# A change to a kernel

A Trainium2 kernel in Tile. Each change is traced through the code before it is run; then its result is given, and at the end why.

## The kernel

This version passes the check below.

~~~python
from contextlib import ExitStack
import concourse.bass as bass
import concourse.tile as tile
from concourse import mybir
from concourse.masks import make_identity
from concourse._compat import with_exitstack
F32 = mybir.dt.float32
BF16 = mybir.dt.bfloat16
F16 = mybir.dt.float16
AF = mybir.ActivationFunctionType
ALU = mybir.AluOpType
AX = mybir.AxisListType
LN_EPS = 1e-5
ATT_EPS = 1e-6
MIN_SCALE = 1e-12
BLK = 16
F16_EXPONENT = 0x7C00
DOWN = 1.0 - 3 * 2.0**-24
@with_exitstack
def kernel_body(
    ctx: ExitStack,
    tc: tile.TileContext,
    x: bass.AP,
    wq: bass.AP,
    bq: bass.AP,
    wk: bass.AP,
    bk: bass.AP,
    wv: bass.AP,
    bv: bass.AP,
    gamma: bass.AP,
    w_gate: bass.AP,
    w_up: bass.AP,
    w_down: bass.AP,
    out: bass.AP,
):
    nc = tc.nc
    B, C, L = x.shape
    FF = w_gate.shape[0]
    P = 128
    T = 2
    GT = T * P
    NG = C // GT
    N = B * NG
    KC = L // P
    NB = FF // 64
    HF = T * FF
    NIC = HF // P
    CB = P // BLK
    NS = NIC + T * L // P
    I32 = mybir.dt.int32
    U16 = mybir.dt.uint16
    ctx.enter_context(tc.manual_schedule())
    const = ctx.enter_context(tc.tile_pool(name="const", bufs=1))
    small = ctx.enter_context(tc.tile_pool(name="small", bufs=3))
    tok = ctx.enter_context(tc.tile_pool(name="tok", bufs=1))
    alg = ctx.enter_context(tc.tile_pool(name="alg", bufs=1))
    ps_tp = ctx.enter_context(tc.tile_pool(name="ps_tp", bufs=2, space=bass.MemoryType.PSUM))
    ps_gu = ctx.enter_context(tc.tile_pool(name="ps_gu", bufs=2, space=bass.MemoryType.PSUM))
    ps_od = ctx.enter_context(tc.tile_pool(name="ps_od", bufs=2, space=bass.MemoryType.PSUM))
    dram = ctx.enter_context(tc.tile_pool(name="dram", bufs=2, space=bass.MemoryType.DRAM))
    ps_at = ctx.enter_context(tc.tile_pool(name="ps_at", bufs=1, space=bass.MemoryType.PSUM))
    ps_gr = ctx.enter_context(tc.tile_pool(name="ps_gr", bufs=1, space=bass.MemoryType.PSUM))
    def group_of(t: bass.AP, n: int) -> bass.AP:
        b, g = divmod(n, NG)
        return t[b, g * GT : (g + 1) * GT, :].rearrange("(p t) d -> p t d", t=T)
    x_sb = {}
    def load_x(n: int):
        if n < N:
            xt = tok.tile([P, T, L], F32, tag="x", name=f"x_{n}", bufs=6)
            nc.sync.dma_start(xt, group_of(x, n))
            x_sb[n] = xt
    x_last = {}
    def reload_x(n: int):
        if 0 <= n < N:
            x_last[n] = tok.tile([P, T, L], F32, tag="xl", name=f"xl_{n}", bufs=3)
            nc.sync.dma_start(x_last[n], group_of(x, n))
    chunks = [(j0, min(4, NB - j0)) for j0 in range(0, NB, 4)]
    wgu_n = []
    load_x(0)
    for j0, nb in chunks:
        if j0 == 8:
            load_x(1)
        w = tok.tile([P, HF], F32, tag="h", name=f"wgu_n{j0}", bufs=3)
        rows = slice(j0 * 64, (j0 + nb) * 64)
        for p0, part, queue in ((0, w_gate, nc.scalar), (64, w_up, nc.sync)):
            queue.dma_start(
                w[p0 : p0 + 64, 0 : nb * L].rearrange("p (j k) -> p j k", k=L),
                part[rows, :].rearrange("(j p) k -> p j k", p=64),
            )
        wgu_n.append(w)
    load_x(2)
    wqk_n = const.tile([P, 2, KC, L], F32, tag="wqk_n", name="wqk_n")
    nc.sync.dma_start(wqk_n[:, 0], wq.rearrange("(t p) k -> p t k", p=P))
    nc.sync.dma_start(wqk_n[:, 1], wk.rearrange("(t p) k -> p t k", p=P))
    load_x(3)
    wv_sb = const.tile([P, KC, L + 2], F32, tag="wv", name="wv_sb")
    for i in range(2):
        o = i * (P + 1)
        nc.sync.dma_start(
            wv_sb[:, :, o : o + P], wv[:, i * P : (i + 1) * P].rearrange("(t p) k -> p t k", p=P)
        )
    bqk_col = const.tile([P, 2 * KC], F32, tag="bqk", name="bqk_col")
    nc.sync.dma_start(bqk_col[:, 0:KC], bq.rearrange("(c p) -> p c", p=P))
    nc.sync.dma_start(bqk_col[:, KC:], bk.rearrange("(c p) -> p c", p=P))
    nc.sync.dma_start(wv_sb[:, :, P], bv.rearrange("(c p) -> p c", p=P))
    gam = const.tile([P, 1], F32, tag="gam", name="gam")
    nc.sync.dma_start(gam, gamma.partition_broadcast(P))
    load_x(4)
    load_x(5)
    ident = const.tile([P, P], F32, tag="ident", name="ident")
    make_identity(nc, ident)
    ones = const.tile([P, P], F32, tag="ones", name="ones")
    nc.gpsimd.memset(ones, 1.0)
    nc.gpsimd.memset(wv_sb[:, :, L + 1 : L + 2], 1.0)
    xns = []
    for i in range(5):
        xn = const.tile([P, T, L + 1], F32, tag=f"xn{i}", name=f"xn{i}")
        nc.gpsimd.memset(xn[:, :, L : L + 1], 1.0)
        xns.append(xn)
    nc.scalar.activation(small.tile([P, 1], F32, tag="warm", name="warm"), ones[:, 0:1], AF.Silu)
    def largest(sc: bass.AP, src: bass.AP):
        nc.vector.tensor_reduce(
            sc, src.rearrange("p a (n k) -> p a n k", k=BLK), AX.X, ALU.max, apply_absolute_value=True
        )
    def inverse(sc: bass.AP, nm: str, turned=None) -> bass.AP:
        n = sc.shape[1]
        tag = "invw" if turned is None else "inv"
        inv = small.tile([P, NS * CB], F32, tag=tag, name=f"inv_{nm}", bufs=2)[:, 0:n]
        nc.vector.tensor_scalar(sc, sc, 1.0 / 6.0, MIN_SCALE, ALU.mult, ALU.max)
        if turned is None:
            nc.vector.reciprocal(inv, sc)
        else:
            nc.vector.reciprocal(inv.rearrange("p (g b) -> p g b", b=CB), turned)
        return inv
    def over(src: bass.AP, inv: bass.AP, F: int, kind: str, nm: str, sc=None):
        a = src.shape[1]
        most = T * L if kind == "x" else HF
        tag, bufs = {"x": ("yx", 2), "h": ("yh", 1), "w": ("hqt", 2)}[kind]
        y = tok.tile([P, most], F32, tag=tag, name=f"y_{nm}", bufs=bufs)[:, 0:F]
        nc.vector.scalar_tensor_tensor(
            y.rearrange("p (a n k) -> p a n k", a=a, k=BLK),
            src.rearrange("p a (n k) -> p a n k", k=BLK),
            DOWN,
            inv.rearrange("p (a n) -> p a n", a=a).unsqueeze(3).to_broadcast([P, a, F // a // BLK, BLK]),
            ALU.mult,
            ALU.mult,
        )
        return sc, y, F, kind, nm
    def scaled(src: bass.AP, F: int, kind: str, nm: str, multiplier=nc.vector):
        n, a = F // BLK, src.shape[1]
        most = T * L if kind == "x" else HF
        sc = small.tile([P, most // BLK], F32, tag="scx" if kind == "x" else "sch", name=f"sc_{nm}")[:, 0:n]
        largest(sc, src)
        inv = inverse(sc, nm)
        if multiplier is nc.vector:
            return over(src, inv, F, kind, nm, sc)
        nc.vector.tensor_scalar(inv, inv, DOWN, None, ALU.mult)
        y = tok.tile([P, most], F32, tag="hqt", name=f"y_{nm}", bufs=2)[:, 0:F]
        multiplier.tensor_tensor(
            y.rearrange("p (a n k) -> p a n k", a=a, k=BLK),
            src.rearrange("p a (n k) -> p a n k", k=BLK),
            inv.rearrange("p (a n) -> p a n", a=a).unsqueeze(3).to_broadcast([P, a, n // a, BLK]),
            ALU.mult,
        )
        return sc, y, F, kind, nm
    def short(state):
        sc, y, F, kind, nm = state
        most = T * L if kind == "x" else HF
        t = tok.tile([P, most], F16, tag="tx" if kind == "x" else "th", name=f"t_{nm}", bufs=2)[:, 0:F]
        upper = y.bitcast(BF16).rearrange("p (f two) -> p f two", two=2)[:, :, 1]
        nc.scalar.activation(t, upper, AF.Copy, scale=1.0 + 2.0**-9)
        return t
    def on_grid(state, t):
        sc, y, F, kind, nm = state
        most = T * L if kind == "x" else HF
        m = tok.tile([P, most], BF16, tag="mx" if kind == "x" else "mh", name=f"m_{nm}")[:, 0:F]
        nc.vector.tensor_scalar(m.bitcast(U16), t.bitcast(U16), F16_EXPONENT, None, ALU.bitwise_and)
        nc.vector.tensor_scalar(m, m.bitcast(F16), 1.0, 96.0, ALU.max, ALU.mult)
        q = t.bitcast(BF16)
        nc.vector.tensor_tensor(q, m, t, ALU.add)
        nc.vector.tensor_tensor(q, q, m, ALU.subtract)
        return q
    def rounded(state, t, multiplier=nc.vector) -> bass.AP:
        sc, y, F, kind, nm = state
        q = on_grid(state, t)
        multiplier.tensor_tensor(
            y.rearrange("p (n k) -> p n k", k=BLK),
            q.rearrange("p (n k) -> p n k", k=BLK),
            sc.unsqueeze(2).to_broadcast([P, F // BLK, BLK]),
            ALU.mult,
        )
        return y
    def inv_sqrt(dst: bass.AP, v: bass.AP, nm: str):
        first = inv_sqrt_first(v, nm)
        inv_sqrt_steps(dst, v, *first)
    def inv_sqrt_first(v: bass.AP, nm: str):
        shape = list(v.shape)
        y = small.tile(shape, F32, tag=f"isq_y{shape}", name=f"isq_y_{nm}")
        r = small.tile(shape, F32, tag=f"isq_r{shape}", name=f"isq_r_{nm}")
        nc.vector.tensor_scalar(y.bitcast(I32), v.bitcast(I32), 1, None, ALU.logical_shift_right)
        nc.vector.tensor_scalar(
            y.bitcast(I32), y.bitcast(I32), -1.0, float(0x5F3759DF), ALU.mult, ALU.add
        )
        return y, r
    def inv_sqrt_steps(dst: bass.AP, v: bass.AP, y: bass.AP, r: bass.AP):
        for i in range(3):
            nc.gpsimd.tensor_tensor(r, y, y, ALU.mult)
            nc.gpsimd.tensor_tensor(r, r, v, ALU.mult)
            nc.gpsimd.tensor_scalar(r, r, -0.5, 1.5, ALU.mult, ALU.add)
            nc.gpsimd.tensor_tensor(y if i < 2 else dst, y, r, ALU.mult)
    stats, xnt, xqt, hs, gates = {}, {}, {}, {}, {}
    grams, whole, ready = {}, {}, {}
    def statistics(*ns: int):
        ns = [n for n in ns if n < N]
        if not ns:
            return
        K = T * len(ns)
        mv = small.tile([P, 3 * T, 2], F32, tag="mv", name=f"mv_{ns[0]}")[:, 0:K, :]
        st = small.tile([P, 3 * T, 6], F32, tag="bn", name=f"bn_{ns[0]}", bufs=2)[:, 0:K, :]
        for i, n in enumerate(ns):
            for t in range(T):
                nc.vector.bn_stats(st[:, i * T + t, :], x_sb[n][:, t, :])
        for i in range(K):
            nc.vector.bn_aggr(mv[:, i, :], st[:, i, :])
        ve = small.tile([P, 3 * T], F32, tag="ve", name=f"ve_{ns[0]}", bufs=2)[:, 0:K]
        nc.vector.tensor_scalar(ve, mv[:, :, 1], LN_EPS, None, ALU.add)
        return ns, mv, ve, inv_sqrt_first(ve, f"ln{ns[0]}")
    def deviations(state):
        if state is None:
            return
        ns, mv, ve, first = state
        K = T * len(ns)
        rstd = small.tile([P, 3 * T], F32, tag="rstd", name=f"rstd_{ns[0]}")[:, 0:K]
        inv_sqrt_steps(rstd, ve, *first)
        for i, n in enumerate(ns):
            part = slice(i * T, (i + 1) * T)
            stats[n] = mv[:, part, :], rstd[:, part]
    def normalize(n: int):
        if n >= N:
            return
        mv, rstd = stats.pop(n)
        for t in range(T):
            nc.vector.tensor_scalar(
                xns[n % len(xns)][:, t, 0:L],
                x_sb[n][:, t, :],
                mv[:, t, 0:1],
                rstd[:, t : t + 1],
                ALU.subtract,
                ALU.mult,
            )
    def evict(dst: bass.AP, src: bass.AP):
        nc.scalar.copy(dst, src)
    def gram_step(n: int):
        if n >= N:
            return
        b, g = divmod(n, NG)
        if g == 0:
            grams[b] = ps_gr.tile([P, 512], F32, tag="gram", name=f"gram_{b}")
        xn = xns[n % len(xns)]
        for t in range(T):
            for c, o in ((0, 0), (1, L + 1)):
                nc.tensor.matmul(
                    grams[b][:, o : o + L + 1 - c * P],
                    xn[:, t, c * P : (c + 1) * P],
                    xn[:, t, c * P : L + 1],
                    start=(g == 0 and t == 0 and c == 0),
                    stop=(g == NG - 1 and t == T - 1),
                    skip_group_check=True,
                )
    def turn_xn(n: int):
        if n >= N:
            return
        xn = xns[n % len(xns)]
        tp = ps_tp.tile([P, 512], F32, tag="tp", name=f"tp_xn{n}")
        for c in range(KC):
            for t in range(T):
                o = c * GT + t * P
                nc.tensor.transpose(tp[:, o : o + P], xn[:, t, c * P : (c + 1) * P], ident)
        xt = tok.tile([P, KC, GT], F32, tag="xnt", name=f"xnt_{n}", bufs=11)
        evict(xt.rearrange("p c t -> p (c t)"), tp)
        xnt[n] = xt
    def tokens(n: int) -> bass.AP:
        return xns[n % len(xns)][:, :, 0:L]
    def scale_x(n: int):
        return scaled(tokens(n), T * L, "x", f"x{n}")
    def xqt_tile(n: int):
        xqt[n] = tok.tile([P, T, KC, P], F32, tag="xqt", name=f"xqt_{n}", bufs=2)
        return xqt[n].rearrange("p t c k -> p (t c k)")
    def turn_xq(n: int, xq: bass.AP):
        tp = ps_tp.tile([P, 512], F32, tag="tp", name=f"tp_xq{n}")
        for o in range(0, T * L, P):
            nc.tensor.transpose(tp[:, o : o + P], xq[:, o : o + P], ident)
        evict(xqt_tile(n), tp)
    scales, spread_sc, turned = {}, {}, {}
    def scale_h(n: int, m: int = N):
        ng = NS if m < N else NIC
        scales[n] = small.tile([P, NS * CB], F32, tag="scs", name=f"scs_{n}", bufs=2)[:, 0 : ng * CB]
        sc = scales[n].rearrange("p (b g) -> p g b", b=CB)
        src = hs.pop(n).rearrange("p (t f) -> p t f", t=T)
        largest(sc[:, 0:NIC, :], src)
        if m < N:
            largest(sc[:, NIC:, :], tokens(m))
        inv = inverse(scales[n], f"h{n}", sc)
        inv_x[n] = inv[:, NIC * CB :]
        return over(src, inv[:, 0 : NIC * CB], HF, "h", f"h{n}")
    inv_x = {}
    def scale_x_of(n: int, h: int):
        return over(tokens(n), inv_x.pop(h), T * L, "x", f"x{n}")
    def turn_scales(key):
        sc = scales.pop(key)
        n = sc.shape[1]
        tp = ps_tp.tile([P, 512], F32, tag="tp", name=f"tp_sc{key}")
        nc.tensor.transpose(tp[0:n, 0:P], sc, ident)
        st = small.tile([P, P], F32, tag="sct", name=f"sct_{key}", bufs=2)
        evict(st[0:n, :], tp[0:n, 0:P])
        there = dram.tile([NS * CB, P], F32, tag="there", name=f"there_{key}")
        nc.sync.dma_start(there[0:n, :], st[0:n, :])
        se = tok.tile([P, NS * P], F32, tag="se", name=f"se_{key}", bufs=2)[:, 0 : n * BLK]
        nc.sync.dma_start(
            se,
            there[0:n, :]
            .rearrange("(b g) t -> b (g t)", b=CB)
            .unsqueeze(1)
            .to_broadcast([CB, BLK, n * BLK]),
        )
        se = se.rearrange("p (g t) -> p g t", t=P)
        spread_sc[key] = se
    def turn_q(kind: str, n: int, q: bass.AP):
        F = q.shape[1]
        qt = tok.tile([P, F // P, P], BF16, tag=f"qt{kind}", name=f"qt_{kind}{n}", bufs=2 if kind == "h" else 1)
        nc.sync.dma_start_transpose(qt, q)
        turned[kind, n] = qt
    def rescale_x(n: int, key: int):
        nc.vector.tensor_tensor(
            xqt_tile(n),
            turned.pop(("x", n)).rearrange("p g t -> p (g t)"),
            spread_sc[key][:, NIC:, :].rearrange("p g t -> p (g t)"),
            ALU.mult,
        )
    def rescale_h(n: int):
        ht = tok.tile([P, HF], F32, tag="hqt", name=f"hqt_{n}", bufs=2)
        hqt[n] = ht.rearrange("p (g t) -> p g t", t=P)
        nc.vector.tensor_tensor(
            ht,
            turned.pop(("h", n)).rearrange("p g t -> p (g t)"),
            spread_sc[n][:, 0:NIC, :].rearrange("p g t -> p (g t)"),
            ALU.mult,
        )
    def gate_up(n: int, t: int, j0: int, nb: int):
        if n not in hs:
            hs[n] = tok.tile([P, HF], F32, tag="h", name=f"h_{n}", bufs=3)
        gu = ps_gu.tile([P, 512], F32, tag="gu", name=f"gu_{n}_{t}_{j0}")
        for c in range(KC):
            nc.tensor.matmul(
                gu[:, : nb * P],
                xqt[n][:, t, c, :],
                wgu[:, c, j0 * P : (j0 + nb) * P],
                start=(c == 0),
                stop=(c == KC - 1),
            )
        pair = gu[:, : nb * P].rearrange("p (j s f) -> p j s f", s=2, f=64)
        si = tok.tile([P, 4, 64], F32, tag="si", name=f"si_{n}_{t}_{j0}", bufs=3)
        nc.scalar.activation(si[:, :nb, :], pair[:, :, 0, :], AF.Silu)
        up = tok.tile([P, 4, 64], F32, tag="up", name=f"up_{n}_{t}_{j0}", bufs=3)
        nc.scalar.copy(up[:, :nb, :], pair[:, :, 1, :])
        o = t * FF + j0 * 64
        nc.gpsimd.tensor_tensor(
            hs[n][:, o : o + nb * 64],
            si[:, :nb, :].rearrange("p j f -> p (j f)"),
            up[:, :nb, :].rearrange("p j f -> p (j f)"),
            ALU.mult,
        )
    hqt = {}
    def down(n: int):
        od = ps_od.tile([P, T, L], F32, tag="od", name=f"dn_{n}")
        half = NIC // T
        for t in range(T):
            for i in range(half + 1):
                nc.tensor.matmul(
                    od[:, t, :],
                    hqt[n][:, t * half + i, :],
                    wdt[:, t * (half + 1) + i, :],
                    start=(i == 0),
                    stop=(i == half),
                )
        hqt.pop(n)
        return od
    def gate_of(n: int, od):
        gate = tok.tile([P, T, L], F32, tag="gate", name=f"gate_{n}", bufs=7)
        nc.scalar.activation(gate, od, AF.Silu)
        gates[n] = gate
    zero = alg.tile([P, 512], BF16, tag="zero", name="zero")
    nc.gpsimd.memset(zero, 0.0)
    def open_bank(pool, tag: str):
        od = pool.tile([P, 512], F32, tag=tag, name=f"zero_{tag}")
        nc.tensor.matmul(od, zero[:, 0:P], zero, start=True, stop=True)
    def preset(n: int, pool=ps_at, tag: str = "at"):
        m_b = whole[n // NG][1]
        ready[n] = pool.tile([P, T, L], F32, tag=tag, name=f"at_{n}")
        nc.scalar.copy(ready[n], m_b.unsqueeze(1).to_broadcast([P, T, L]))
    def attend(n: int):
        M = whole[n // NG][0]
        xt = xnt.pop(n)
        for t in range(T):
            for c in range(KC):
                nc.tensor.matmul(
                    ready[n][:, t, :],
                    xt[:, c, t * P : (t + 1) * P],
                    M[:, c, :],
                    start=False,
                    stop=(c == KC - 1),
                    skip_group_check=True,
                )
    def gated(n: int, od):
        nc.vector.tensor_tensor(gates[n], gates[n], od, ALU.mult)
    def finish(n: int, adder):
        if n < 0:
            return
        gate = gates.pop(n)
        adder.tensor_tensor(gate, gate, x_last.pop(n), ALU.add)
        to_store.append((n, gate))
    to_store = []
    def store():
        while to_store:
            n, gate = to_store.pop()
            nc.sync.dma_start(group_of(out, n), gate)
    def spread_rows(dst: bass.AP, t: bass.AP, nm: str):
        ps = ps_tp.tile([P, 512], F32, tag="tp", name=f"pb_{nm}")
        for c in range(KC):
            nc.tensor.transpose(
                ps[:, c * P : (c + 1) * P], t[:, c : c + 1].to_broadcast([P, P]), ident
            )
        evict(dst, ps[:, 0:L])
    def attention(b: int):
        gram = grams[b]
        S = alg.tile([P, KC, L + 1], F32, tag="S", name=f"S_{b}")
        evict(S[:, 0, :], gram[:, 0 : L + 1])
        evict(S[:, 1, P : L + 1], gram[:, L + 1 : L + 2 + P])
        yield
        yield
        ps = ps_tp.tile([P, 512], F32, tag="tp", name=f"pS_{b}")
        nc.tensor.transpose(ps[:, 0:P], S[:, 0, P:L], ident)
        evict(S[:, 1, 0:P], ps[:, 0:P])
        u_b = alg.tile([P, L], F32, tag="row", name=f"ub_{b}", bufs=3)
        spread_rows(u_b, S[:, :, L], f"u{b}")
        yield
        n2 = small.tile([P, 2 * KC], F32, tag="n2", name=f"n2_{b}", bufs=1)
        ru = small.tile([P, 2 * KC], F32, tag="ru", name=f"ru_{b}", bufs=1)
        Q = alg.tile([P, KC, L], F32, tag="Q", name=f"Q_{b}")
        yield
        yield
        xs = []
        for i, (pool, tag) in enumerate(
            ((ps_od, "od"), (ps_tp, "tp"), (ps_tp, "tp"), (ps_od, "od"))
        ):
            ps = pool.tile([P, 512], F32, tag=tag, name=f"px_{b}_{i}")
            for k in range(KC):
                nc.tensor.matmul(
                    ps[:, 0 : L + 1],
                    wqkt[:, k, i * P : (i + 1) * P],
                    S[:, k, :],
                    start=(k == 0),
                    stop=(k == KC - 1),
                )
            xs.append(ps)
        yield
        yield
        yield
        for i, ps in enumerate(xs):
            s, t = divmod(i, KC)
            prod = alg.tile([P, L], F32, tag="prod", name=f"prod_{b}_{i}")
            nc.vector.scalar_tensor_tensor(
                prod,
                ps[:, 0:L],
                1.0,
                wqk_n[:, s, t, :],
                ALU.mult,
                ALU.mult,
                accum_out=n2[:, i : i + 1],
            )
            nc.vector.tensor_copy(ru[:, i : i + 1], ps[:, L : L + 1])
            if s == 0:
                nc.vector.scalar_tensor_tensor(
                    Q[:, t, :], u_b, bqk_col[:, i : i + 1], ps[:, 0:L], ALU.mult, ALU.add
                )
        yield
        r = small.tile([P, 2 * KC], F32, tag="r", name=f"r_{b}", bufs=1)
        nc.vector.tensor_tensor(r, ru, nb_col, ALU.add)
        nc.vector.tensor_tensor(ru, ru, r, ALU.add)
        nc.vector.tensor_tensor(ru, ru, bqk_col, ALU.mult)
        nc.vector.tensor_tensor(n2, n2, ru, ALU.add)
        inv = small.tile([P, 2 * KC], F32, tag="invn", name=f"inv_{b}", bufs=1)
        inv_sqrt(inv, n2, f"n{b}")
        nc.gpsimd.tensor_tensor(r, r, inv, ALU.mult)
        yield
        yield
        yield
        yield
        for t in range(KC):
            nc.vector.tensor_scalar(Q[:, t, :], Q[:, t, :], inv[:, t : t + 1], None, ALU.mult)
        yield
        ps = ps_tp.tile([P, KC, L], F32, tag="tp", name=f"pq_{b}")
        for k in range(KC):
            for t in range(KC):
                nc.tensor.transpose(
                    ps[:, k, t * P : (t + 1) * P], Q[:, t, k * P : (k + 1) * P], ident
                )
        R = alg.tile([P, KC, L], F32, tag="R", name=f"R_{b}")
        evict(R, ps)
        yield
        yield
        r_b = alg.tile([P, L], F32, tag="row", name=f"rb_{b}", bufs=3)
        spread_rows(r_b, r[:, 0:KC], f"r{b}")
        ps = ps_od.tile([P, KC, L], F32, tag="od", name=f"pa_{b}")
        for c in range(KC):
            j = slice(L + c * P, L + (c + 1) * P)
            for k in range(KC):
                nc.tensor.matmul(
                    ps[:, c, :], wqkt[:, k, j], R[:, k, :], start=(k == 0), stop=(k == KC - 1)
                )
        yield
        yield
        yield
        G1 = alg.tile([P, KC, L], F32, tag="G1", name=f"G1_{b}")
        for c in range(KC):
            i = KC + c
            nc.vector.scalar_tensor_tensor(
                G1[:, c, :], r_b, bqk_col[:, i : i + 1], ps[:, c, :], ALU.mult, ALU.add
            )
            nc.vector.tensor_scalar(
                G1[:, c, :], G1[:, c, :], inv[:, i : i + 1], 1.0, ALU.mult, ALU.add
            )
        pts = []
        for t in range(KC):
            ps = ps_tp.tile([P, 512], F32, tag="tp", name=f"pm_{b}_{t}")
            for k in range(KC):
                nc.tensor.matmul(
                    ps[:, 0 : L + 2],
                    G1[:, k, t * P : (t + 1) * P],
                    wv_sb[:, k, :],
                    start=(k == 0),
                    stop=(k == KC - 1),
                )
            pts.append(ps)
        yield
        yield
        yield
        tg = small.tile([P, KC], F32, tag="tg", name=f"tg_{b}", bufs=1)
        for t, ps in enumerate(pts):
            nc.vector.scalar_tensor_tensor(
                tg[:, t : t + 1], r[:, t : t + 1], ATT_EPS, ps[:, L + 1 : L + 2], ALU.mult, ALU.add
            )
        nc.vector.reciprocal(tg, tg)
        nc.vector.tensor_scalar(tg, tg, gam, None, ALU.mult)
        MT = alg.tile([P, KC, L + 1], F32, tag="MT", name=f"MT_{b}")
        for t, ps in enumerate(pts):
            d = slice(t * (P + 1), t * (P + 1) + P)
            rest = slice(0, P + 1) if t else slice(P, L + 1)
            nc.vector.scalar_tensor_tensor(
                MT[:, t, d], ps[:, d], tg[:, t : t + 1], ident, ALU.mult, ALU.add
            )
            nc.vector.tensor_scalar(MT[:, t, rest], ps[:, rest], tg[:, t : t + 1], None, ALU.mult)
        yield
        ps = ps_tp.tile([P, KC, L], F32, tag="tp", name=f"pM_{b}")
        for k in range(KC):
            o = k * (P + 1)
            for t in range(KC):
                nc.tensor.transpose(ps[:, k, t * P : (t + 1) * P], MT[:, t, o : o + P], ident)
        M = alg.tile([P, KC, L], F32, tag="M", name=f"M_{b}", bufs=2)
        evict(M, ps)
        m_b = alg.tile([P, L], F32, tag="mrow", name=f"mb_{b}", bufs=2)
        spread_rows(m_b, MT[:, :, P], f"m{b}")
        whole[b] = M, m_b
    wgu = const.tile([P, KC, NB * P], F32, tag="wgu", name="wgu")
    def scale_gu(i: int, multiplier):
        nb = chunks[i][1]
        return scaled(wgu_n[i][:, 0 : nb * L].unsqueeze(1), nb * L, "w", f"gu{i}", multiplier)
    def turn_gu(i: int, wz):
        j0, nb = chunks[i]
        for c in range(KC):
            tp = ps_tp.tile([P, 512], F32, tag="tp", name=f"tp_gu{j0}_{c}")
            for j in range(nb):
                nc.tensor.transpose(
                    tp[:, j * P : (j + 1) * P], wz[:, j * L + c * P : j * L + (c + 1) * P], ident
                )
            evict(wgu[:, c, j0 * P : (j0 + nb) * P], tp[:, : nb * P])
    wdt = const.tile([P, NIC + 1, L], F32, tag="wdt", name="wdt")
    def turn_d(wdz):
        half = NIC // T
        H = P // 2
        ends = small.tile([P, KC, P], F32, tag="ends", name="ends", bufs=1)
        w3 = wdz.rearrange("p (t f) -> p t f", t=KC)
        nc.scalar.copy(ends[:, :, 0:H], w3[:, :, FF - H : FF])
        nc.scalar.copy(ends[:, :, H:P], w3[:, :, 0:H])
        nc.gpsimd.memset(wdt[H:P, half, :], 0.0)
        nc.gpsimd.memset(wdt[0:H, half + 1, :], 0.0)
        for i in range(0, NIC - 1, 2):
            tp = ps_tp.tile([P, 512], F32, tag="tp", name=f"tp_d{i}")
            at = [i + k if i + k < half else i + k + 2 for k in range(2)]
            for k in range(2):
                f0 = at[k] * P if at[k] < half else (at[k] - half - 2) * P + H
                for t in range(KC):
                    nc.tensor.transpose(
                        tp[:, k * L + t * P : k * L + (t + 1) * P], w3[:, t, f0 : f0 + P], ident
                    )
            for k in range(2):
                evict(wdt[:, at[k], :], tp[:, k * L : (k + 1) * L])
        tp = ps_tp.tile([P, 512], F32, tag="tp", name="tp_d")
        for t in range(KC):
            nc.tensor.transpose(tp[:, t * P : (t + 1) * P], ends[:, t, :], ident)
        evict(wdt[0:H, half, :], tp[0:H, 0:L])
        evict(wdt[H:P, half + 1, :], tp[H:P, 0:L])
    wqkt = const.tile([P, KC, 2 * L], F32, tag="wqkt", name="wqkt")
    def turn_qk():
        for c in range(KC):
            tp = ps_tp.tile([P, 512], F32, tag="tp", name=f"tp_qk{c}")
            for s in range(2):
                for t in range(KC):
                    o = s * L + t * P
                    nc.tensor.transpose(
                        tp[:, o : o + P], wqk_n[:, s, t, c * P : (c + 1) * P], ident
                    )
            evict(wqkt[:, c, :], tp)
    nb_col = const.tile([P, 2 * KC], F32, tag="nb", name="nb_col")
    def spread_biases():
        nc.gpsimd.tensor_scalar(nb_col, bqk_col, float(C), None, ALU.mult)
    def pieces(n: int, i: int):
        for t in range(T):
            gate_up(n, t, *chunks[i])
    open_bank(ps_at, "at")
    moments = statistics(0)
    w0 = scale_gu(0, nc.vector)
    deviations(moments)
    tw = short(w0)
    w1 = scale_gu(1, nc.gpsimd)
    moments = statistics(1)
    deviations(moments)
    normalize(0)
    gram_step(0)
    turn_xn(0)
    s_x = scale_x(0)
    tx = short(s_x)
    wz = rounded(w0, tw)
    tw = short(w1)
    xz = rounded(s_x, tx)
    turn_gu(0, wz)
    turn_xq(0, xz)
    wz = rounded(w1, tw, nc.gpsimd)
    pieces(0, 0)
    normalize(1)
    gram_step(1)
    turn_xn(1)
    s_x = scale_x(1)
    tx = short(s_x)
    w2 = scale_gu(2, nc.gpsimd)
    turn_gu(1, wz)
    pieces(0, 1)
    tw = short(w2)
    turn_xq(1, rounded(s_x, tx))
    moments = statistics(2, 3)
    deviations(moments)
    wz = rounded(w2, tw)
    pieces(1, 0)
    pieces(1, 1)
    normalize(2)
    s_x = scale_x(2)
    tx = short(s_x)
    turn_gu(2, wz)
    pieces(0, 2)
    pieces(1, 2)
    gram_step(2)
    turn_xn(2)
    wd_n = tok.tile([P, NS * P], F32, tag="se", name="wd_n", bufs=2)[:, 0:HF]
    nc.sync.dma_start(
        wd_n.rearrange("p (t i) -> p t i", t=KC), w_down.rearrange("(t p) i -> p t i", p=P)
    )
    load_x(6)
    load_x(7)
    load_x(8)
    turn_xq(2, rounded(s_x, tx))
    turn_qk()
    normalize(3)
    s_x = scale_x(3)
    tx = short(s_x)
    pieces(2, 0)
    pieces(2, 1)
    moments = statistics(4, 5, 6)
    deviations(moments)
    wd = scaled(wd_n.unsqueeze(1), HF, "w", "d")
    td = short(wd)
    pieces(2, 2)
    gram_step(3)
    turn_xn(3)
    turn_xq(3, rounded(s_x, tx))
    wdz = rounded(wd, td)
    normalize(4)
    h_state = scale_h(0, 4)
    s_x = scale_x_of(4, 0)
    spread_biases()
    att = None
    def turn():
        if att:
            next(att, None)
    def close(f: int, adder):
        if f in ready:
            gated(f, ready.pop(f))
            finish(f, adder)
    for s in range(2, N - 1):
        load_x(s + 7)
        reload_x(s - 7)
        more_x = s + 3 < N
        now = [s - 1] if s < N - 3 else [s - 1, s] if s == N - 3 else [s]
        before = [s - 2] if s < N - 2 else [s - 2, s - 1]
        work = []
        def take(h: int):
            h_state = scale_h(h, s + 3)
            work.append((h, h_state, short(h_state)))
        pieces(s + 1, 0)
        if s == 2:
            gram_step(4)
            pieces(3, 1)
            th = short(h_state)
            pieces(3, 2)
            tx = short(s_x)
            turn_scales(0)
            turn_q("h", 0, on_grid(h_state, th))
            turn_q("x", 4, on_grid(s_x, tx))
            normalize(5)
            turn_d(wdz)
            turn_xn(4)
            gram_step(5)
            take(1)
        else:
            gram_step(s + 3)
            pieces(s + 1, 1)
            if more_x and (s + 3) % NG == NG - 1:
                att = attention((s + 3) // NG)
            turn()
            take(now[0])
            pieces(s + 1, 2)
        if s % 2:
            deviations(moments)
        turn()
        close(s - 8, nc.gpsimd)
        for h in now[1:]:
            take(h)
        if more_x:
            s_x = scale_x_of(s + 3, now[0])
            tx = short(s_x)
        if s + 2 < N:
            rescale_x(s + 2, s - 2)
        turn_xn(s + 3)
        for h in now:
            turn_scales(h)
        turn()
        if s >= 7:
            preset(s - 7)
        if s >= 3:
            od = down(s - 3)
        turn()
        if s >= 3:
            gate_of(s - 3, od)
        if s >= 7:
            attend(s - 7)
        turn()
        for h, h_state, th in work:
            turn_q("h", h, on_grid(h_state, th))
        turn()
        if more_x:
            turn_q("x", s + 3, on_grid(s_x, tx))
        for h in before:
            rescale_h(h)
        store()
        normalize(s + 4)
        if s % 2 == 0:
            moments = statistics(s + 5, s + 6)
        turn()
    n = N - 1
    turn()
    h_state = scale_h(n)
    th = short(h_state)
    while next(att, att) is not att:
        pass
    open_bank(ps_gr, "gram")
    gate_of(n - 3, down(n - 3))
    turn_scales(n)
    turn_q("h", n, on_grid(h_state, th))
    close(n - 8, nc.gpsimd)
    rescale_h(n - 1)
    gate_of(n - 2, down(n - 2))
    for f in range(n - 7, N):
        reload_x(f)
        preset(f, *((ps_at, "at") if f % 2 else (ps_gr, "gram")))
        attend(f)
        if f > n - 7:
            close(f - 1, nc.gpsimd if f % 2 else nc.vector)
            store()
        if f == n - 5:
            rescale_h(n)
        if f == n - 6:
            gate_of(n - 1, down(n - 1))
        if f == n - 3:
            gate_of(n, down(n))
    close(n, nc.vector)
    store()
_INS = [
    'L0_attn_x',
    'L0_attn_Wq',
    'L0_attn_bq',
    'L0_attn_Wk',
    'L0_attn_bk',
    'L0_attn_Wv',
    'L0_attn_bv',
    'L0_attn_gamma',
    'L0_ffn_w_gate',
    'L0_ffn_w_up',
    'L0_ffn_w_down',
]
_OUTS = [((4, 2048, 256), 'float32')]
def kernel(**inputs):
    import numpy as _np
    import concourse.bacc as _bacc
    import concourse.tile as _tile
    from concourse import mybir as _mybir
    from concourse.bass_utils import run_bass_kernel_spmd as _run
    nc = _bacc.Bacc("TRN2", target_bir_lowering=False, num_devices=1)
    arrays, args = {}, []
    for name in _INS:
        a = _np.ascontiguousarray(inputs[name])
        arrays[f"in_{name}_dram"] = a
        args.append(nc.dram_tensor(f"in_{name}_dram", a.shape, _mybir.dt.from_np(a.dtype), kind="ExternalInput").ap())
    for i, (shape, dtype) in enumerate(_OUTS):
        dt = _mybir.dt.from_np(_np.dtype(dtype))
        args.append(nc.dram_tensor(f"out_{i}_dram", shape, dt, kind="ExternalOutput").ap())
    with _tile.TileContext(nc) as tc:
        kernel_body(tc, *args)
    r = _run(nc, [arrays], core_ids=[0])
    got = tuple(r.results[0][f"out_{i}_dram"] for i in range(len(_OUTS)))
    return got[0]
~~~

## The check

Each version is built for the chip and then run in the instruction-level simulator with its race detector on. The run must end, and the outputs must be finite and agree with the reference within bounds. A version can fail by a data race, a semaphore race, a deadlock, NaN or inf, wrong values, a read of memory that it has not written, or a refusal by the build. The simulator fills memory that was never written with NaN and refuses most reads of bytes that still belong to an earlier tile. Tile gives a tile its slot at its first write; tiles of one tag take their slots in the order in which the code first writes them, while other ready work may be reordered; a deadlock over slots is found when the kernel is built.

## Change 1, to the kernel above

~~~diff
--- before.py
+++ after.py
@@ -80,7 +80,7 @@
     for j0, nb in chunks:
         if j0 == 8:
             load_x(1)
-        w = tok.tile([P, HF], F32, tag="h", name=f"wgu_n{j0}", bufs=3)
+        w = tok.tile([P, HF], F32, tag="h", name=f"wgu_n{j0}", bufs=4)
         rows = slice(j0 * 64, (j0 + nb) * 64)
         for p0, part, queue in ((0, w_gate, nc.scalar), (64, w_up, nc.sync)):
             queue.dma_start(
@@ -348,7 +348,7 @@
         )
     def gate_up(n: int, t: int, j0: int, nb: int):
         if n not in hs:
-            hs[n] = tok.tile([P, HF], F32, tag="h", name=f"h_{n}", bufs=3)
+            hs[n] = tok.tile([P, HF], F32, tag="h", name=f"h_{n}", bufs=4)
         gu = ps_gu.tile([P, 512], F32, tag="gu", name=f"gu_{n}_{t}_{j0}")
         for c in range(KC):
             nc.tensor.matmul(
@@ -386,7 +386,7 @@
         hqt.pop(n)
         return od
     def gate_of(n: int, od):
-        gate = tok.tile([P, T, L], F32, tag="gate", name=f"gate_{n}", bufs=7)
+        gate = tok.tile([P, T, L], F32, tag="gate", name=f"gate_{n}", bufs=6)
         nc.scalar.activation(gate, od, AF.Silu)
         gates[n] = gate
     zero = alg.tile([P, 512], BF16, tag="zero", name="zero")
@@ -505,7 +505,7 @@
                 nc.tensor.transpose(
                     ps[:, k, t * P : (t + 1) * P], Q[:, t, k * P : (k + 1) * P], ident
                 )
-        R = alg.tile([P, KC, L], F32, tag="R", name=f"R_{b}")
+        R = alg.tile([P, KC, L], F32, tag="S", name=f"R_{b}")
         evict(R, ps)
         yield
         yield
@@ -552,7 +552,7 @@
             )
         nc.vector.reciprocal(tg, tg)
         nc.vector.tensor_scalar(tg, tg, gam, None, ALU.mult)
-        MT = alg.tile([P, KC, L + 1], F32, tag="MT", name=f"MT_{b}")
+        MT = alg.tile([P, KC, L + 1], F32, tag="Q", name=f"MT_{b}")
         for t, ps in enumerate(pts):
             d = slice(t * (P + 1), t * (P + 1) + P)
             rest = slice(0, P + 1) if t else slice(P, L + 1)
~~~

### Trace

1. The diff, hunk by hunk.
   - `w` in tag `h`: `bufs` 3 to 4.
   - `hs[n]` in tag `h`: `bufs` 3 to 4.
   - `gate` in tag `gate`, a [128, 2, 256] F32 tile of 2048 bytes a partition: `bufs` 7 to 6.
   - `R_b` moves from its own tag to tag `S` of pool `alg` (bufs=1).
   - `MT_b` moves from its own tag to tag `Q` of `alg` (bufs=1).
   Shapes, indices, PSUM tags and instructions stay.

2. Space. `range(0, NIC - 1, 2)` and the half chunk in `turn_d` need an odd NIC = FF/64, and three chunks put it at 9 or 11. At 11, HF = 1408 and an `h` slot is 5632 bytes. The change adds 5632 and removes 2048 (`gate`), 2048 (`R`) and 2056 (`MT`), while `Q` grows by 8. The net is about 512 bytes less. At 9 the saving is larger. Space is no issue.

3. Tag `h`, four slots. The order of first writes is w0, w1, w2, h_0, h_1, h_2, h_3, and so on. h_1 takes w0's slot at `pieces(1, 0)`, and `scale_gu(0)` read w0 long before. h_2 takes w1's at `pieces(2, 0)`, after `scale_gu(1)`. h_3 takes w2's at s=2, after `scale_gu(2)`. h_4 at s=3 takes h_0's, last read by `scale_h(0, 4)` before the loop. A middle trip, s=10: h_11 takes h_7's, read by `take(7)` at s=8. All readers precede the new writers.

4. Tag `S`. Is S_b still needed when `evict(R, ps)` writes? Its last readers are the `px` matmuls with `S[:, k, :]`; R is written several yields later, after Q has been scaled from those results. R's last readers are the `pa` matmuls, and S_{b+1} is made by the next generator eight trips later. R is [P, 2, 256] in a 2056-byte slot and is wholly written by `evict`. This closes.

5. Tag `Q`. Q_b is last read by the `pq` transposes, which feed R, then G1, then `pts`, on which MT depends. MT's ranges are 0:128 and 128:257 for t=0, 129:257 and 0:129 for t=1, so every column is written. MT's readers, the `pM` transposes and `spread_rows`, come before Q_{b+1}. No cycle appears.

6. Tag `gate` in the loop, six slots: gate n reuses gate n-6. Trip s writes gate s-3, which needs gate s-9 released. `close(s-8)` at trip s-1 handles gate s-9, and that trip's `store()` issues its DMA. At s=9, gate 6 needs gate 0, which was closed and stored at s=8. At s=30, gate 27 needs gate 21, closed and stored at s=29. The loop holds.

7. The tail, n=31. Trip s=30 closed and stored gate 22. `gate_of(n - 3, down(n - 3))` writes gate 28 into gate 22's slot, which is fine. `close(n - 8, nc.gpsimd)` then finishes gate 23, present in `ready` from `preset(23)` at s=30; it only appends to `to_store`. No `store()` follows it directly.

8. Next comes `gate_of(n - 2, down(n - 2))`: gate 29 needs gate 23's slot. Where is gate 23's last access? It is the DMA in the first tail `store()`, reached at f=25 because of `if f > n - 7`. Between them lie `preset(24)`, `attend(24)`, `preset(25)`, `attend(25)` and `close(24)`. The Silu of gate 29 therefore waits on a DMA written later in the program.

9. Can that DMA issue anyway? `to_store.pop()` takes the last entry, so the sync queue gets gate 24's store first, then gate 23's. Gate 24's store needs `gated(24)`, which needs `attend(24)`, which accumulates onto `ready[24]` written by `nc.scalar.copy` in `preset(24)`. That copy stands behind gate 29's Silu on ScalarE. The Trainium skill's PSUM page describes the ScalarE queue as strict FIFO. The ring is: Silu 29 waits for store 23, behind store 24, on gated 24, on attend 24, on preset 24, behind Silu 29.

10. Could reordering break the ring? The body enters `tc.manual_schedule()`, which suggests that the written order is kept, though its lines are not printed. With seven slots gate 29 would reuse gate 22, already stored, and gate 30 at f=25 would reuse a slot that this trip's store frees. Seven is thus exactly the tail's need, and six falls one short.

11. Weighing: the `h`, `S` and `Q` changes close, and space shrinks. The gate tail holds 23 through 28 unreleased when gate 29 asks for a seventh slot, with a circular wait in written order. The forecast is a slot deadlock, found at build; the one doubt is a scheduler free to hoist `preset(24)` over the Silu.

Verdict before the run: it deadlocks (chance of passing: 4 in 100).

### Result

The version deadlocked.

~~~text
DeadlockException: Deadlock detected!
Tile gate_29_5311 (needed by I-5312, InstActivation from kernel.py::390) is waiting for a slot of tag 'gate' of pool 'tok' (bufs=6); all of that tag's slots are held by gate_23_4604, gate_24_4757, gate_25_4899, gate_26_5075, gate_27_5202, gate_28_5277.
If the tiles on a line above must be live at the same time, raise bufs= for their tag or give some of them another tag.
  line 835, in kernel: with _tile.TileContext(nc) as tc:
~~~

## Trying a fix

Steps 8 and 9 found this fault: gate_29 asks for a seventh place in tag gate (bufs=6) while gate_23 to gate_28 hold all six, because the DMA that frees gate_23 is written after the Silu of gate_29. The repair tried here issues that store before `gate_of(n - 2, down(n - 2))`.

~~~diff
--- before.py
+++ after.py
@@ -787,4 +787,5 @@
     turn_q("h", n, on_grid(h_state, th))
     close(n - 8, nc.gpsimd)
+    store()
     rescale_h(n - 1)
     gate_of(n - 2, down(n - 2))
~~~

Gate 23 is stored before gate 29 is written. Gate 30 then takes gate 24's slot at f=25, just after that trip's store, and gate 31 takes gate 25's at f=28, stored at f=26, so six slots suffice. Space and the h, S and Q changes are untouched. The early DMA waits only on work written before it. The remaining risk is a fault that only the simulated run would show. Chance of passing: 93 in 100.

The patched version passed the check.

The run confirms that six slots suffice once gate 23 is stored before gate 29 is written; the patched version was not run on a chip. The patch cures the fault. It gives up an overlap: the Silu of gate 29 now waits for that store, where seven slots let it start without. Another place to mend is `bufs=7` for `gate`, which would not need the early store; its 2048 bytes a partition are more than change 1 saves by step 2, so the space would have to be counted again. The hunks for `h`, `S` and `Q` passed together, and no run tested one alone.

## Why change 1 failed

A slot is freed by the last access to its tile. For a gate that is the DMA which `store()` issues, not the entry which `finish` appends to `to_store`. The rule is Tile's slot handling, with the written order that `tc.manual_schedule()` keeps on ScalarE and on the sync queue closing the ring. Before the change the seventh slot protected these lines: gate 29 took the slot of gate 22, already stored at s=30.

On a chip. The build stops while the instructions are being ordered, so no program exists and nothing reaches a chip.

The trace in hindsight. The forecast was right, and by the real cause. Steps 7 to 9 decided it, and they hold: gate 23 is finished but not stored before gate 29 is written. Recounted, the loop's reuse of gate s-9 holds up to s=30. Step 10 rested on the unprinted meaning of `tc.manual_schedule()`; the result settles that nothing hoisted `preset(24)` over the Silu. Its count of seven belongs to the old place of the store: the patched version needs six. Step 2 inferred NIC as 9 or 11, since FF is not printed. The trace named no second fault. The patched version keeps the changes to tags `h`, `S` and `Q`, which supports steps 3 to 5.

To carry over. When `bufs` of a tile freed by a deferred store is lowered, count live tiles in the epilogue as well as in the steady loop. Find the statement that issues the last DMA, not the one that queues it, and compare its place with the next write needing that slot.
